# A change to a kernel

A Trainium2 kernel in Tile for eight cores. Each change is traced through the code before it is run; then its result is given, and at the end why.

## The inputs

From the reference program:

~~~python
kernel_name = 'mk_seq_preln_d1_jaxref_r4_785af5'
~~~

The reference program's inputs, by name, type and shape, before any split over the cores:

~~~text
L0_attn_x: bfloat16 [32, 512, 256]
L0_attn_Wq: bfloat16 [256, 256]
L0_attn_Wk: bfloat16 [256, 256]
L0_attn_Wv: bfloat16 [256, 256]
L0_attn_Wu: bfloat16 [256, 256]
L0_attn_bu: bfloat16 [256]
L0_ffn_W_r: bfloat16 [256, 256]
L0_ffn_W_k: bfloat16 [256, 256]
L0_ffn_W_v: bfloat16 [256, 256]
L0_ffn_mu_r: bfloat16 [256]
L0_ffn_mu_k: bfloat16 [256]
~~~

## The kernel

This version passes the check below.

~~~python
import numpy as np
from concourse import bass, mybir
BF = mybir.dt.bfloat16
F32 = mybir.dt.float32
ACT = mybir.ActivationFunctionType
ALU = mybir.AluOpType
NB = 4
T = 512
C = 256
NCORES = 8
def input_shard_spec():
    return {"L0_attn_x": (("core_a", "core_b", "hbm"), None, None)}
def _np_bf16(a):
    return a.astype(mybir.dt.np(BF))
def kernel(tc, ins, outs):
    nc = tc.nc
    x_d = ins["L0_attn_x"]
    out_d = outs[0]
    half = 128
    theta = (1.0 / 10000.0 ** (np.arange(half, dtype=np.float32) / np.float32(half))).astype(np.float32)
    ang = theta[:, None] * np.arange(T, dtype=np.float32)[None, :]
    cs_np = np.stack([np.cos(ang), np.sin(ang)], axis=1).astype(np.float32)
    cs_d = nc.inline_tensor(_np_bf16(cs_np.reshape(128, 2 * T)), name="rope_cs")
    id_d = nc.inline_tensor(_np_bf16(np.eye(128, dtype=np.float32)), name="ident")
    ET = mybir.EngineType
    from contextlib import ExitStack
    with ExitStack() as es:
        const = es.enter_context(tc.tile_pool(name="const", bufs=1))
        wk = es.enter_context(tc.tile_pool(name="wk", bufs=2))
        wkp = es.enter_context(tc.tile_pool(name="wkp", bufs=5))
        ps_s = es.enter_context(tc.tile_pool(name="ps_s", bufs=3, space=bass.MemoryType.PSUM))
        ps_av = es.enter_context(tc.tile_pool(name="ps_av", bufs=1, space=bass.MemoryType.PSUM))
        ps_m = es.enter_context(tc.tile_pool(name="ps_m", bufs=1, space=bass.MemoryType.PSUM))
        every = const.tile([128, 2 * NB, NCORES, 2 * C], BF, name="every")
        cc_ = es.enter_context(tc.collective(replica_groups=[list(range(8))], shared_outs=[every[:]], sems=2 * NB))
        es.enter_context(tc.manual_schedule(engines={ET.PE, ET.Activation, ET.DVE, ET.Pool, ET.SP}))
        def mt(shape, dt, name):
            return ps_m.tile(shape, dt, tag="m", name=name)
        def st_(shape, dt, name):
            return ps_s.tile(shape, dt, tag="s", name=name)
        xt = [const.tile([128, 4, C], BF, name=f"x{b}") for b in range(NB)]
        ident = const.tile([128, 128], BF, name="identb")
        cs = const.tile([128, 2, T], BF, name="cs")
        def load_x(b, t0, t1):
            nc.sync.dma_start(out=xt[b][:, t0:t1, :],
                              in_=x_d[b, 128 * t0:128 * t1].rearrange("(a p) c -> p a c", p=128))
        def load_w(name, perm, eng):
            w = const.tile([128, 2, C], BF, name="w_" + name)
            src = ins[name]
            pat = "(p a) c -> p a c" if perm else "(a p) c -> p a c"
            eng.dma_start(out=w[:], in_=src[:, :].rearrange(pat, a=2))
            return w
        load_x(0, 0, 2)
        w_q = load_w("L0_attn_Wq", True, nc.scalar)
        nc.scalar.dma_start(out=ident[:], in_=id_d[:, :])
        w_k = load_w("L0_attn_Wk", True, nc.scalar)
        load_x(0, 2, 4)
        nc.sync.dma_start(out=cs[:].rearrange("p a t -> p (a t)"), in_=cs_d[:, :])
        w_v = load_w("L0_attn_Wv", False, nc.sync)
        mhalf = const.tile([128, 4], F32, name="mhalf")
        nc.gpsimd.memset(mhalf[:], -0.5)
        qk = [const.tile([128, 4, 2, T], BF, name=f"qk{i}") for i in range(2)]
        va = [const.tile([128, 4, 16, 17], BF, name=f"va{i}") for i in range(2)]
        nc.vector.memset(qk[0][:].rearrange("p a b t -> p (a b t)").bitcast(F32), 0.0)
        nc.gpsimd.memset(va[0][:, :, :, 16:17], 1.0)
        late = {}
        def late_loads():
            for b in range(1, NB):
                load_x(b, 0, 4)
            late["w_u"] = load_w("L0_attn_Wu", False, nc.sync)
            late["wf_r"] = load_w("L0_ffn_W_r", False, nc.sync)
            late["wf_k"] = load_w("L0_ffn_W_k", False, nc.sync)
            late["wf_v"] = load_w("L0_ffn_W_v", False, nc.sync)
            mu = const.tile([128, 2, 2], F32, name="mu")
            nc.gpsimd.dma_start(out=mu[:, 0, :], in_=ins["L0_ffn_mu_r"][:].rearrange("(a p) -> p a", p=128))
            nc.gpsimd.dma_start(out=mu[:, 1, :], in_=ins["L0_ffn_mu_k"][:].rearrange("(a p) -> p a", p=128))
            bu = const.tile([128, C], F32, name="bu")
            nc.gpsimd.dma_start(out=bu[:], in_=ins["L0_attn_bu"][:].unsqueeze(0).broadcast_to([128, C]))
            omu = const.tile([128, 2, 2], F32, name="omu")
            nc.gpsimd.memset(qk[1][:].rearrange("p a b t -> p (a b t)").bitcast(F32), 0.0)
            nc.gpsimd.memset(va[1][:, :, :, 16:17], 1.0)
            nc.gpsimd.tensor_scalar(out=omu[:], in0=mu[:], scalar1=-1.0, scalar2=1.0, op0=ALU.mult, op1=ALU.add)
            late["mu"], late["bu"], late["omu"] = mu, bu, omu
        def transpose_w(w, p):
            for cc in range(2):
                for dd in range(2):
                    nc.tensor.transpose(p[:, cc, dd * 128:(dd + 1) * 128], w[:, dd, cc * 128:(cc + 1) * 128], ident[:])
        def wt_tile(name):
            return const.tile([128, 2, C], BF, name="wt_" + name)
        ffw = {}
        def ffn_u():
            p = mt([128, 2, C], BF, "pw")
            transpose_w(late["w_u"], p)
            ffw["u"] = wt_tile("u")
            nc.vector.tensor_copy(ffw["u"][:], p[:])
        def ffn_mu(key, i):
            p = mt([128, 2, C], BF, "pw")
            transpose_w(late["wf_" + key], p)
            a, bb = wt_tile(key + "a"), wt_tile(key + "b")
            for cc in range(2):
                nc.vector.tensor_scalar_mul(a[:, cc, :], p[:, cc, :], late["mu"][:, i, cc:cc + 1])
                nc.vector.tensor_scalar_mul(bb[:, cc, :], p[:, cc, :], late["omu"][:, i, cc:cc + 1])
            ffw[key + "a"], ffw[key + "b"] = a, bb
        def ffn_v():
            p = mt([128, 2, C], BF, "pw")
            transpose_w(late["wf_v"], p)
            ffw["v"] = wt_tile("v2")
            nc.vector.tensor_scalar_mul(ffw["v"][:], p[:], 0.5)
        def ln_stats(src, n):
            st = wk.tile([128, n, 6], F32, tag=f"st{n}", name="st")
            mv = wk.tile([128, n, 2], F32, tag=f"mv{n}", name="mv")
            rs = wk.tile([128, n], F32, tag=f"rs{n}", name="rs")
            for i in range(n):
                nc.vector.bn_stats(out=st[:, i, :], in_=src[:, i, :])
            for i in range(n):
                nc.vector.bn_aggr(out=mv[:, i, :], in_=st[:, i, :])
            nc.gpsimd.tensor_scalar(out=rs[:], in0=mv[:, :, 1], scalar1=1e-5, scalar2=None, op0=ALU.add)
            nc.gpsimd.tensor_tensor(out=rs[:], in0=rs[:], in1=mhalf[:, :n], op=ALU.pow)
            return mv, rs
        def ln_apply(src, n, out, mv, rs):
            for i in range(n):
                nc.vector.tensor_scalar(out=out[:, i, :], in0=src[:, i, :], scalar1=mv[:, i, 0:1],
                                        scalar2=rs[:, i:i + 1], op0=ALU.subtract, op1=ALU.mult)
        state = {}
        xnT = [None] * NB
        xb = [None] * NB
        def pre_stats(b):
            state["mv"] = ln_stats(xt[b], 4)
        def pre_apply(b):
            xn = wk.tile([128, 4, C], BF, tag="xn", name="xn")
            state["xn"] = xn
            ln_apply(xt[b], 4, xn, *state["mv"])
            pre_xb(b)
        def pre_xb(b):
            xb[b] = wk.tile([128, 4, C], F32, tag="xb", name="xb")
            for t in range(4):
                nc.gpsimd.tensor_tensor(out=xb[b][:, t, :], in0=xt[b][:, t, :], in1=late["bu"][:], op=ALU.add)
        def pre_xnT(b):
            xn = state["xn"]
            p = mt([128, 2, T], BF, "pxt")
            for cc in range(2):
                for t in range(4):
                    nc.tensor.transpose(p[:, cc, t * 128:(t + 1) * 128], xn[:, t, cc * 128:(cc + 1) * 128], ident[:])
            xnT[b] = wk.tile([128, 2, T], BF, tag="xnT", name="xnT")
            nc.vector.tensor_copy(xnT[b][:], p[:])
        def proj(b, w_i, e, p, t0, t1, tt, tt0):
            wt = (wt_q, wt_k)[w_i]
            wtv = wt[:].rearrange("p a (e d) -> p a e d", e=2)
            n = t1 - t0
            for cc in range(2):
                nc.tensor.matmul(p, lhsT=wtv[:, cc, e, :], rhs=xnT[b][:, cc, t0:t1], start=(cc == 0), stop=(cc == 1))
            nc.vector.tensor_tensor(out=tt[:, w_i, 2 * e:2 * e + 2, tt0:tt0 + n],
                                    in0=p.unsqueeze(1).broadcast_to([128, 2, n]), in1=cs[:, :, t0:t1], op=ALU.mult)
        def pre_proj(b, w_i, e):
            if w_i == 0 and e == 0:
                state["tt"] = wk.tile([128, 2, 4, T], BF, tag="ropet", name="ropet")
            p = mt([128, T], F32, "pqk")
            proj(b, w_i, e, p[:], 0, T, state["tt"], 0)
        def rope(b, eng, tt, t0, t1, tag):
            n = t1 - t0
            re = wk.tile([128, 2, n], BF, tag="re" + tag, name="re")
            im = wk.tile([128, 2, n], BF, tag="im" + tag, name="im")
            eng.tensor_tensor(out=re[:], in0=tt[:, :, 0, :], in1=tt[:, :, 3, :], op=ALU.subtract)
            eng.tensor_tensor(out=im[:], in0=tt[:, :, 1, :], in1=tt[:, :, 2, :], op=ALU.add)
            for g in range(4):
                nc.sync.dma_start(out=qk[b % 2][0:128:4, g, :, t0:t1], in_=re[32 * g:32 * g + 32, :, :])
                nc.sync.dma_start(out=qk[b % 2][1:128:4, g, :, t0:t1], in_=im[32 * g:32 * g + 32, :, :])
        def pre_v(b, tp, p=None, eng=None):
            if p is None:
                p = mt([128, 2, C], F32, "pv")
            for t in range(2):
                tok = (2 * tp + t) * 128
                for cc in range(2):
                    nc.tensor.matmul(p[:, t, :], lhsT=xnT[b][:, cc, tok:tok + 128], rhs=wt_v[:, cc, :],
                                     start=(cc == 0), stop=(cc == 1))
            if eng is None:
                nc.vector.tensor_copy(va[b % 2][:, 2 * tp:2 * tp + 2, :, 0:16],
                                      p[:].rearrange("p t (h d) -> p t h d", d=16))
            else:
                nc.scalar.copy(va[b % 2][:, 2 * tp:2 * tp + 2, :, 0:16],
                               p[:].rearrange("p t (h d) -> p t h d", d=16))
        x2T = [None] * NB
        def post_at(u):
            at = state[("attn", u)]
            p = mt([128, 2, 256], BF, "pat")
            for cc in range(2):
                for t in range(2):
                    nc.tensor.transpose(p[:, cc, t * 128:(t + 1) * 128], at[:, t, cc * 128:(cc + 1) * 128], ident[:])
            atT = wk.tile([128, 2, 256], BF, tag="atT", name="atT")
            nc.vector.tensor_copy(atT[:], p[:])
            state[("atT", u)] = atT
        def post_wu(u):
            b, qh = divmod(u, 2)
            atT = state[("atT", u)]
            p2 = mt([128, 2, C], F32, "pwu")
            for t in range(2):
                for cc in range(2):
                    nc.tensor.matmul(p2[:, t, :], lhsT=atT[:, cc, t * 128:(t + 1) * 128], rhs=ffw["u"][:, cc, :],
                                     start=(cc == 0), stop=(cc == 1))
            x1 = wk.tile([128, 2, C], F32, tag="x1", name="x1")
            nc.vector.tensor_tensor(out=x1[:], in0=p2[:], in1=xb[b][:, 2 * qh:2 * qh + 2, :], op=ALU.add)
            state[("x1", u)] = x1
            state["mv2"] = ln_stats(x1, 2)
        def post_apply(u):
            x2n = wk.tile([128, 2, C], BF, tag="x2n", name="x2n")
            ln_apply(state[("x1", u)], 2, x2n, *state["mv2"])
            state["x2n"] = x2n
        def post_x2T(u):
            b, qh = divmod(u, 2)
            x2n = state["x2n"]
            p = mt([128, 2, 256], BF, "px2")
            for cc in range(2):
                for t in range(2):
                    nc.tensor.transpose(p[:, cc, t * 128:(t + 1) * 128], x2n[:, t, cc * 128:(cc + 1) * 128], ident[:])
            if qh == 0:
                x2T[b] = wk.tile([128, 2, 2 + T], BF, tag="x2T", name="x2T")
                nc.vector.memset(x2T[b][:, :, 0:2], 0.0)
            nc.vector.tensor_copy(x2T[b][:, :, 2 + 256 * qh:2 + 256 * qh + 256], p[:])
        def post_k(u, eng=None):
            b, qh = divmod(u, 2)
            o = 2 + 256 * qh
            xx = x2T[b]
            p = mt([128, 2, 256], F32, "pk")
            for f in range(2):
                i = 0
                for w, sh in (("ka", 0), ("kb", 1)):
                    for cc in range(2):
                        nc.tensor.matmul(p[:, f, :], lhsT=ffw[w][:, cc, f * 128:(f + 1) * 128],
                                         rhs=xx[:, cc, o - sh:o - sh + 256], start=(i == 0), stop=(i == 3))
                        i += 1
            rk = wk.tile([128, 2, 256], BF, tag="rk", name="rk")
            nc.vector.tensor_scalar_max(rk[:], p[:], 0.0)
            ks = wk.tile([128, 2, 256], BF, tag="ks", name="ks")
            (eng or nc.gpsimd).tensor_tensor(out=ks[:], in0=rk[:], in1=rk[:], op=ALU.mult)
            state[("ks", u)] = ks
        def post_r(u):
            b, qh = divmod(u, 2)
            o = 2 + 256 * qh
            xx = x2T[b]
            p2 = mt([128, 2, C], F32, "pr")
            for t in range(2):
                i = 0
                for w, sh in (("ra", 0), ("rb", 1)):
                    for cc in range(2):
                        s = o + 128 * t - sh
                        nc.tensor.matmul(p2[:, t, :], lhsT=xx[:, cc, s:s + 128], rhs=ffw[w][:, cc, :],
                                         start=(i == 0), stop=(i == 3))
                        i += 1
            state["pr"] = p2
        def post_tanh(u):
            th = wk.tile([128, 2, C], F32, tag="th", name="th")
            nc.scalar.activation(th[:], state["pr"][:], ACT.Tanh, scale=0.5)
            state[("th", u)] = th
        def post_v2(u):
            b, qh = divmod(u, 2)
            ks, th, x1 = state[("ks", u)], state[("th", u)], state[("x1", u)]
            p = mt([128, 2, C], F32, "pv2")
            for t in range(2):
                for f in range(2):
                    nc.tensor.matmul(p[:, t, :], lhsT=ks[:, f, t * 128:(t + 1) * 128], rhs=ffw["v"][:, f, :],
                                     start=(f == 0), stop=(f == 1))
            o = wk.tile([128, 2, C], F32, tag="o", name="o")
            nc.vector.scalar_tensor_tensor(out=o[:], in0=th[:], scalar=1.0, in1=p[:], op0=ALU.add, op1=ALU.mult)
            y = wk.tile([128, 2 * C], BF, tag="y", name="y")
            nc.vector.tensor_tensor(out=y[:], in0=o[:].rearrange("p a c -> p (a c)"),
                                    in1=x1[:].rearrange("p a c -> p (a c)"), op=ALU.add)
            cc_.remote_dma_broadcast_einops(every[:, u], y[:], remote_sem=cc_.sems[u], repeat="R p f -> S p R f")
        def store(u):
            b, qh = divmod(u, 2)
            cc_.wait_inc(cc_.sems[u], 16, acquire=[every[:, u]])
            for t in range(2):
                o0 = qh * 256 + t * 128
                nc.sync.dma_start(
                    out=out_d[:, o0:o0 + 128, :].rearrange("(r b) p c -> b p r c", b=NB)[b],
                    in_=every[:, u, :, t * C:(t + 1) * C])
        NSLOT = 8 * 2 * NB
        order = [(g, kp) for g in range(4) for kp in range(2)]
        s_tiles = {}
        p_tiles = {}
        def emit_S(k):
            u, i = divmod(k, 8)
            b, qh = divmod(u, 2)
            g, kp = order[i]
            tl = [st_([128, 2, 2, 256], F32, "s") for _ in range(2)]
            for kl in range(2):
                for j in range(4):
                    kc = 2 * kp + kl
                    nc.tensor.matmul(tl[j // 2][:, j % 2, kl, :],
                                     lhsT=qk[b % 2][32 * j:32 * j + 32, g, 1, kc * 128:(kc + 1) * 128],
                                     rhs=qk[b % 2][32 * j:32 * j + 32, g, 0, qh * 256:(qh + 1) * 256],
                                     start=(kl == 0), stop=(kl == 1), skip_group_check=True)
            s_tiles[k] = tl
        def emit_exp(k, h):
            p = wkp.tile([128, 2, 2, 256], BF, tag="p", name="p")
            nc.scalar.activation(p[:], s_tiles[k][h][:], ACT.Exp, scale=0.25)
            p_tiles[(k, h)] = p
        def emit_AV(k, hh):
            u, i = divmod(k, 8)
            b, qh = divmod(u, 2)
            g, kp = order[i]
            if i % 4 == 0 and hh == 0:
                state["av"] = ps_av.tile([128, 2, 8, 17], F32, tag="av", name="av")
            if i == 0 and hh == 0:
                state[("attn", u)] = wk.tile([128, 2, C], BF, tag="attn", name="attn")
            av = state["av"]
            p = p_tiles.pop((k, hh))
            for jj in range(2):
                j = 2 * hh + jj
                for kl in range(2):
                    for t in range(2):
                        first = i % 4 == 0 and j == 0 and kl == 0 and t == 0
                        last = i % 4 == 3 and j == 3 and kl == 1 and t == 1
                        nc.tensor.matmul(av[:, t, 4 * (g % 2) + j, :], lhsT=p[:, jj, kl, t * 128:(t + 1) * 128],
                                         rhs=va[b % 2][:, 2 * kp + kl, 4 * g + j, :], start=first, stop=last,
                                         skip_group_check=True)
            if i % 4 == 3 and hh == 1:
                rc = wk.tile([128, 2, 8, 1], F32, tag="rc", name="rc")
                nc.vector.reciprocal(rc[:], av[:, :, :, 16:17])
                hb = (g // 2) * 128
                nc.vector.tensor_tensor(
                    out=state[("attn", u)][:, :, hb:hb + 128].rearrange("p t (h d) -> p t h d", d=16),
                    in0=av[:, :, :, 0:16], in1=rc[:].broadcast_to([128, 2, 8, 16]), op=ALU.mult)
        jobs = {}
        def at(k, pos, fn):
            jobs.setdefault((k, pos), []).append(fn)
        def run(k, pos):
            for f in jobs.get((k, pos), []):
                f()
        for u in range(2 * NB):
            b, qh = divmod(u, 2)
            k0 = 8 * (u + 1)
            at(k0 + 1, "a", lambda u=u: post_at(u))
            at(k0 + 2, "a", lambda u=u: post_wu(u))
            at(k0 + 3, "a", lambda u=u: post_apply(u))
            at(k0 + 4, "a", lambda u=u: post_x2T(u))
            at(k0 + 5, "a", lambda u=u: post_k(u))
            at(k0 + 6, "a", lambda u=u: post_r(u))
            at(k0 + 6, "t", lambda u=u: post_tanh(u))
            at(k0 + 7, "a", lambda u=u: post_v2(u))
            at(k0 + 9, "b", lambda u=u: store(u))
        at(0, "b", late_loads)
        at(2, "a", ffn_u)
        at(3, "a", lambda: ffn_mu("r", 0))
        at(4, "a", lambda: ffn_mu("k", 1))
        at(5, "a", ffn_v)
        at(5, "b", lambda: pre_xb(0))
        for b in range(1, NB):
            k0 = 16 * (b - 1)
            at(k0 + 1, "b", lambda b=b: pre_stats(b))
            at(k0 + 2, "b", lambda b=b: pre_apply(b))
            at(k0 + 3, "b", lambda b=b: pre_xnT(b))
            at(k0 + 5, "b", lambda b=b: pre_proj(b, 0, 0))
            at(k0 + 6, "b", lambda b=b: pre_proj(b, 0, 1))
            at(k0 + 7, "b", lambda b=b: pre_proj(b, 1, 0))
            at(k0 + 8, "a", lambda b=b: pre_proj(b, 1, 1))
            at(k0 + 9, "b", lambda b=b: rope(b, nc.gpsimd, state["tt"], 0, T, "f"))
            at(k0 + 11, "a", lambda b=b: pre_v(b, 0))
            at(k0 + 12, "b", lambda b=b: pre_v(b, 1))
        pq = st_([128, 2, C], BF, "pwq")
        transpose_w(w_q, pq)
        wt_q = wt_tile("q")
        nc.scalar.copy(wt_q[:], pq[:])
        pk_ = st_([128, 2, C], BF, "pwk")
        transpose_w(w_k, pk_)
        wt_k = wt_tile("k")
        nc.scalar.copy(wt_k[:], pk_[:])
        wt_v = wt_tile("v")
        xnT[0] = wk.tile([128, 2, T], BF, tag="xnT", name="xnT")
        xn0 = wk.tile([128, 4, C], BF, tag="xn", name="xn")
        mvs = [ln_stats(xt[0][:, 2 * h:2 * h + 2, :], 2) for h in range(2)]
        for h in range(2):
            ln_apply(xt[0][:, 2 * h:2 * h + 2, :], 2, xn0[:, 2 * h:2 * h + 2, :], *mvs[h])
            p = mt([128, 2, 256], BF, "pxt")
            for cc in range(2):
                for t in range(2):
                    nc.tensor.transpose(p[:, cc, t * 128:(t + 1) * 128], xn0[:, 2 * h + t, cc * 128:(cc + 1) * 128], ident[:])
            nc.vector.tensor_copy(xnT[0][:, :, 256 * h:256 * h + 256], p[:])
            tt = wk.tile([128, 2, 4, 256], BF, tag="tth", name="tth")
            pp = st_([128, 4, 512], F32, "pqk") if False else None
            for w_i in range(2):
                pp = st_([128, 2, 512], F32, "pqk")
                for e in range(2):
                    proj(0, w_i, e, pp[:, e, 0:256], 256 * h, 256 * h + 256, tt, 0)
            rope(0, nc.vector, tt, 256 * h, 256 * h + 256, "h")
            if h == 0:
                pv = mt([128, 2, C], BF, "pwv")
                transpose_w(w_v, pv)
                nc.scalar.copy(wt_v[:], pv[:])
            pre_v(0, h, eng=nc.scalar)
        emit_S(0)
        emit_exp(0, 0)
        emit_exp(0, 1)
        for k in range(NSLOT + 10):
            if k + 1 < NSLOT:
                emit_S(k + 1)
                emit_exp(k + 1, 0)
            if 1 <= k <= NSLOT:
                emit_AV(k - 1, 1)
            run(k, "a")
            if k < NSLOT:
                emit_AV(k, 0)
            run(k, "b")
            run(k, "t")
            if k + 1 < NSLOT:
                emit_exp(k + 1, 1)
~~~

## The check

Each version is built for the chip and then run in the instruction-level simulator with its race detector on. The run must end, and the outputs must be finite and agree with the reference within bounds. A version can fail by a data race, a semaphore race, a deadlock, NaN or inf, wrong values, a read of memory that it has not written, or a refusal by the build. The simulator fills memory that was never written with NaN and refuses most reads of bytes that still belong to an earlier tile. Tile gives a tile its slot at its first write; tiles of one tag take their slots in the order in which the code first writes them, while other ready work may be reordered; a deadlock over slots is found when the kernel is built.

## Change 1, to the kernel above

~~~diff
--- before.py
+++ after.py
@@ -27,7 +27,7 @@
     with ExitStack() as es:
         const = es.enter_context(tc.tile_pool(name="const", bufs=1))
         wk = es.enter_context(tc.tile_pool(name="wk", bufs=2))
-        wkp = es.enter_context(tc.tile_pool(name="wkp", bufs=5))
+        wkp = es.enter_context(tc.tile_pool(name="wkp", bufs=10))
         ps_s = es.enter_context(tc.tile_pool(name="ps_s", bufs=3, space=bass.MemoryType.PSUM))
         ps_av = es.enter_context(tc.tile_pool(name="ps_av", bufs=1, space=bass.MemoryType.PSUM))
         ps_m = es.enter_context(tc.tile_pool(name="ps_m", bufs=1, space=bass.MemoryType.PSUM))
@@ -76,11 +76,9 @@
             nc.gpsimd.dma_start(out=mu[:, 1, :], in_=ins["L0_ffn_mu_k"][:].rearrange("(a p) -> p a", p=128))
             bu = const.tile([128, C], F32, name="bu")
             nc.gpsimd.dma_start(out=bu[:], in_=ins["L0_attn_bu"][:].unsqueeze(0).broadcast_to([128, C]))
-            omu = const.tile([128, 2, 2], F32, name="omu")
             nc.gpsimd.memset(qk[1][:].rearrange("p a b t -> p (a b t)").bitcast(F32), 0.0)
             nc.gpsimd.memset(va[1][:, :, :, 16:17], 1.0)
-            nc.gpsimd.tensor_scalar(out=omu[:], in0=mu[:], scalar1=-1.0, scalar2=1.0, op0=ALU.mult, op1=ALU.add)
-            late["mu"], late["bu"], late["omu"] = mu, bu, omu
+            late["mu"], late["bu"] = mu, bu
         def transpose_w(w, p):
             for cc in range(2):
                 for dd in range(2):
@@ -93,14 +91,11 @@
             transpose_w(late["w_u"], p)
             ffw["u"] = wt_tile("u")
             nc.vector.tensor_copy(ffw["u"][:], p[:])
-        def ffn_mu(key, i):
+        def ffn_plain(key):
             p = mt([128, 2, C], BF, "pw")
             transpose_w(late["wf_" + key], p)
-            a, bb = wt_tile(key + "a"), wt_tile(key + "b")
-            for cc in range(2):
-                nc.vector.tensor_scalar_mul(a[:, cc, :], p[:, cc, :], late["mu"][:, i, cc:cc + 1])
-                nc.vector.tensor_scalar_mul(bb[:, cc, :], p[:, cc, :], late["omu"][:, i, cc:cc + 1])
-            ffw[key + "a"], ffw[key + "b"] = a, bb
+            ffw[key] = wt_tile("f" + key)
+            nc.vector.tensor_copy(ffw[key][:], p[:])
         def ffn_v():
             p = mt([128, 2, C], BF, "pw")
             transpose_w(late["wf_v"], p)
@@ -143,28 +138,30 @@
                     nc.tensor.transpose(p[:, cc, t * 128:(t + 1) * 128], xn[:, t, cc * 128:(cc + 1) * 128], ident[:])
             xnT[b] = wk.tile([128, 2, T], BF, tag="xnT", name="xnT")
             nc.vector.tensor_copy(xnT[b][:], p[:])
-        def proj(b, w_i, e, p, t0, t1, tt, tt0):
+        def proj(b, w_i, e, p, t0, t1):
             wt = (wt_q, wt_k)[w_i]
             wtv = wt[:].rearrange("p a (e d) -> p a e d", e=2)
+            for cc in range(2):
+                nc.tensor.matmul(p, lhsT=wtv[:, cc, e, :], rhs=xnT[b][:, cc, t0:t1], start=(cc == 0), stop=(cc == 1))
+        def pre_proj(b, w_i, e):
+            if e == 0:
+                state[("tt", w_i)] = wk.tile([128, 4, T], BF, tag="ropet", name="ropet")
+            p = mt([128, T], F32, "pqk")
+            proj(b, w_i, e, p[:], 0, T)
+            eo = wk.tile([128, T], BF, tag="eo", name="eo")
+            nc.vector.tensor_copy(eo[:], p[:])
+            nc.vector.tensor_tensor(out=state[("tt", w_i)][:, 2 * e:2 * e + 2, :],
+                                    in0=eo[:].unsqueeze(1).broadcast_to([128, 2, T]), in1=cs[:], op=ALU.mult)
+        def rope(b, w0, w1, eng_re, eng_im, tt, t0, t1, tag, q2=None):
             n = t1 - t0
-            for cc in range(2):
-                nc.tensor.matmul(p, lhsT=wtv[:, cc, e, :], rhs=xnT[b][:, cc, t0:t1], start=(cc == 0), stop=(cc == 1))
-            nc.vector.tensor_tensor(out=tt[:, w_i, 2 * e:2 * e + 2, tt0:tt0 + n],
-                                    in0=p.unsqueeze(1).broadcast_to([128, 2, n]), in1=cs[:, :, t0:t1], op=ALU.mult)
-        def pre_proj(b, w_i, e):
-            if w_i == 0 and e == 0:
-                state["tt"] = wk.tile([128, 2, 4, T], BF, tag="ropet", name="ropet")
-            p = mt([128, T], F32, "pqk")
-            proj(b, w_i, e, p[:], 0, T, state["tt"], 0)
-        def rope(b, eng, tt, t0, t1, tag):
-            n = t1 - t0
-            re = wk.tile([128, 2, n], BF, tag="re" + tag, name="re")
-            im = wk.tile([128, 2, n], BF, tag="im" + tag, name="im")
-            eng.tensor_tensor(out=re[:], in0=tt[:, :, 0, :], in1=tt[:, :, 3, :], op=ALU.subtract)
-            eng.tensor_tensor(out=im[:], in0=tt[:, :, 1, :], in1=tt[:, :, 2, :], op=ALU.add)
+            pool = wk if tag == "f" else const
+            re = pool.tile([128, w1 - w0, n], BF, tag="re" + tag, name="re")
+            im = pool.tile([128, w1 - w0, n], BF, tag="im" + tag, name="im")
+            eng_re.tensor_tensor(out=re[:], in0=tt[:, :, 0, :], in1=tt[:, :, 3, :], op=ALU.subtract)
+            eng_im.tensor_tensor(out=im[:], in0=tt[:, :, 1, :], in1=tt[:, :, 2, :], op=ALU.add)
             for g in range(4):
-                nc.sync.dma_start(out=qk[b % 2][0:128:4, g, :, t0:t1], in_=re[32 * g:32 * g + 32, :, :])
-                nc.sync.dma_start(out=qk[b % 2][1:128:4, g, :, t0:t1], in_=im[32 * g:32 * g + 32, :, :])
+                for r, (t_, q_) in enumerate(((re, nc.sync), (im, q2 or nc.sync))):
+                    q_.dma_start(out=qk[b % 2][r:128:4, g, w0:w1, t0:t1], in_=t_[32 * g:32 * g + 32, :, :])
         def pre_v(b, tp, p=None, eng=None):
             if p is None:
                 p = mt([128, 2, C], F32, "pv")
@@ -215,37 +212,45 @@
             if qh == 0:
                 x2T[b] = wk.tile([128, 2, 2 + T], BF, tag="x2T", name="x2T")
                 nc.vector.memset(x2T[b][:, :, 0:2], 0.0)
-            nc.vector.tensor_copy(x2T[b][:, :, 2 + 256 * qh:2 + 256 * qh + 256], p[:])
-        def post_k(u, eng=None):
-            b, qh = divmod(u, 2)
             o = 2 + 256 * qh
             xx = x2T[b]
+            nc.vector.tensor_copy(xx[:, :, o:o + 256], p[:])
+            dx = wk.tile([128, 2, 256], BF, tag="dx", name="dx")
+            state["dx"] = dx
+            nc.gpsimd.tensor_tensor(out=dx[:], in0=xx[:, :, o:o + 256], in1=xx[:, :, o - 1:o + 255], op=ALU.subtract)
+            xk = wk.tile([128, 2, 256], BF, tag="xk", name="xk")
+            xr = wk.tile([128, 2, 256], BF, tag="xr", name="xr")
+            state[("xk", u)], state[("xr", u)] = xk, xr
+            for cc in range(2):
+                nc.gpsimd.tensor_scalar(out=xr[:, cc, :], in0=dx[:, cc, :], scalar1=late["mu"][:, 0, cc:cc + 1],
+                                        scalar2=None, op0=ALU.mult)
+            nc.gpsimd.tensor_tensor(out=xr[:], in0=xr[:], in1=xx[:, :, o - 1:o + 255], op=ALU.add)
+        def post_xk(u):
+            b, qh = divmod(u, 2)
+            o = 2 + 256 * qh
+            dx, xx, xk = state["dx"], x2T[b], state[("xk", u)]
+            for cc in range(2):
+                nc.vector.scalar_tensor_tensor(out=xk[:, cc, :], in0=dx[:, cc, :], scalar=late["mu"][:, 1, cc:cc + 1],
+                                               in1=xx[:, cc, o - 1:o + 255], op0=ALU.mult, op1=ALU.add)
+        def post_k(u):
+            xk = state[("xk", u)]
             p = mt([128, 2, 256], F32, "pk")
             for f in range(2):
-                i = 0
-                for w, sh in (("ka", 0), ("kb", 1)):
-                    for cc in range(2):
-                        nc.tensor.matmul(p[:, f, :], lhsT=ffw[w][:, cc, f * 128:(f + 1) * 128],
-                                         rhs=xx[:, cc, o - sh:o - sh + 256], start=(i == 0), stop=(i == 3))
-                        i += 1
+                for cc in range(2):
+                    nc.tensor.matmul(p[:, f, :], lhsT=ffw["k"][:, cc, f * 128:(f + 1) * 128],
+                                     rhs=xk[:, cc, :], start=(cc == 0), stop=(cc == 1))
+            ks = wk.tile([128, 2, 256], BF, tag="ks", name="ks")
             rk = wk.tile([128, 2, 256], BF, tag="rk", name="rk")
             nc.vector.tensor_scalar_max(rk[:], p[:], 0.0)
-            ks = wk.tile([128, 2, 256], BF, tag="ks", name="ks")
-            (eng or nc.gpsimd).tensor_tensor(out=ks[:], in0=rk[:], in1=rk[:], op=ALU.mult)
+            nc.vector.tensor_tensor(out=ks[:], in0=rk[:], in1=rk[:], op=ALU.mult)
             state[("ks", u)] = ks
         def post_r(u):
-            b, qh = divmod(u, 2)
-            o = 2 + 256 * qh
-            xx = x2T[b]
+            xr = state[("xr", u)]
             p2 = mt([128, 2, C], F32, "pr")
             for t in range(2):
-                i = 0
-                for w, sh in (("ra", 0), ("rb", 1)):
-                    for cc in range(2):
-                        s = o + 128 * t - sh
-                        nc.tensor.matmul(p2[:, t, :], lhsT=xx[:, cc, s:s + 128], rhs=ffw[w][:, cc, :],
-                                         start=(i == 0), stop=(i == 3))
-                        i += 1
+                for cc in range(2):
+                    nc.tensor.matmul(p2[:, t, :], lhsT=xr[:, cc, 128 * t:128 * t + 128], rhs=ffw["r"][:, cc, :],
+                                     start=(cc == 0), stop=(cc == 1))
             state["pr"] = p2
         def post_tanh(u):
             th = wk.tile([128, 2, C], F32, tag="th", name="th")
@@ -275,12 +280,15 @@
                     in_=every[:, u, :, t * C:(t + 1) * C])
         NSLOT = 8 * 2 * NB
         order = [(g, kp) for g in range(4) for kp in range(2)]
+        order0 = [(g, kp) for kp in range(2) for g in range(4)]
+        def gk(k):
+            return order0[k] if k < 8 else order[k % 8]
         s_tiles = {}
         p_tiles = {}
         def emit_S(k):
             u, i = divmod(k, 8)
             b, qh = divmod(u, 2)
-            g, kp = order[i]
+            g, kp = gk(k)
             tl = [st_([128, 2, 2, 256], F32, "s") for _ in range(2)]
             for kl in range(2):
                 for j in range(4):
@@ -297,29 +305,35 @@
         def emit_AV(k, hh):
             u, i = divmod(k, 8)
             b, qh = divmod(u, 2)
-            g, kp = order[i]
-            if i % 4 == 0 and hh == 0:
+            g, kp = gk(k)
+            if (g % 2, kp, hh) == (0, 0, 0):
                 state["av"] = ps_av.tile([128, 2, 8, 17], F32, tag="av", name="av")
-            if i == 0 and hh == 0:
-                state[("attn", u)] = wk.tile([128, 2, C], BF, tag="attn", name="attn")
+                if g == 0:
+                    state[("attn", u)] = wk.tile([128, 2, C], BF, tag="attn", name="attn")
             av = state["av"]
             p = p_tiles.pop((k, hh))
             for jj in range(2):
                 j = 2 * hh + jj
                 for kl in range(2):
                     for t in range(2):
-                        first = i % 4 == 0 and j == 0 and kl == 0 and t == 0
-                        last = i % 4 == 3 and j == 3 and kl == 1 and t == 1
+                        first = (g % 2, kp, j, kl, t) == (0, 0, 0, 0, 0)
+                        last = (g % 2, kp, j, kl, t) == (1, 1, 3, 1, 1)
                         nc.tensor.matmul(av[:, t, 4 * (g % 2) + j, :], lhsT=p[:, jj, kl, t * 128:(t + 1) * 128],
                                          rhs=va[b % 2][:, 2 * kp + kl, 4 * g + j, :], start=first, stop=last,
                                          skip_group_check=True)
-            if i % 4 == 3 and hh == 1:
+            if (g % 2, kp, hh) == (1, 1, 1):
                 rc = wk.tile([128, 2, 8, 1], F32, tag="rc", name="rc")
                 nc.vector.reciprocal(rc[:], av[:, :, :, 16:17])
                 hb = (g // 2) * 128
                 nc.vector.tensor_tensor(
                     out=state[("attn", u)][:, :, hb:hb + 128].rearrange("p t (h d) -> p t h d", d=16),
                     in0=av[:, :, :, 0:16], in1=rc[:].broadcast_to([128, 2, 8, 16]), op=ALU.mult)
+        av_plan = {k: ([], [(k - 1, 1), (k, 0)]) for k in range(NSLOT + 1)}
+        for k in range(4, NSLOT + 1, 4):
+            av_plan[k] = ([(k - 1, 1)], [(k, 0)] if k < NSLOT else [])
+        av_plan.update({0: ([], [(0, 0)]), 1: ([], [(0, 1), (1, 0)]), 2: ([], [(1, 1)]), 3: ([], []), 4: ([], [(4, 0)]),
+                        5: ([], [(4, 1), (5, 0)]), 6: ([(5, 1)], [(2, 0), (2, 1)]),
+                        7: ([], [(3, 0), (3, 1), (6, 0)]), 8: ([(6, 1), (7, 0), (7, 1)], [(8, 0)])})
         jobs = {}
         def at(k, pos, fn):
             jobs.setdefault((k, pos), []).append(fn)
@@ -327,35 +341,37 @@
             for f in jobs.get((k, pos), []):
                 f()
         for u in range(2 * NB):
-            b, qh = divmod(u, 2)
             k0 = 8 * (u + 1)
             at(k0 + 1, "a", lambda u=u: post_at(u))
             at(k0 + 2, "a", lambda u=u: post_wu(u))
-            at(k0 + 3, "a", lambda u=u: post_apply(u))
+            at(k0 + 3, "c", lambda u=u: post_apply(u))
             at(k0 + 4, "a", lambda u=u: post_x2T(u))
-            at(k0 + 5, "a", lambda u=u: post_k(u))
-            at(k0 + 6, "a", lambda u=u: post_r(u))
-            at(k0 + 6, "t", lambda u=u: post_tanh(u))
-            at(k0 + 7, "a", lambda u=u: post_v2(u))
-            at(k0 + 9, "b", lambda u=u: store(u))
+            at(k0 + 5, "c", lambda u=u: post_xk(u))
+            at(k0 + 6, "a", lambda u=u: post_k(u))
+            at(k0 + 7, "a", lambda u=u: post_r(u))
+            at(k0 + 7, "t", lambda u=u: post_tanh(u))
+            at(k0 + 8, "b", lambda u=u: post_v2(u))
+            at(k0 + 11, "b", lambda u=u: store(u))
         at(0, "b", late_loads)
-        at(2, "a", ffn_u)
-        at(3, "a", lambda: ffn_mu("r", 0))
-        at(4, "a", lambda: ffn_mu("k", 1))
-        at(5, "a", ffn_v)
+        at(4, "a", ffn_u)
+        at(5, "a", lambda: ffn_plain("k"))
+        at(6, "a", lambda: ffn_plain("r"))
+        at(7, "b", ffn_v)
         at(5, "b", lambda: pre_xb(0))
         for b in range(1, NB):
             k0 = 16 * (b - 1)
-            at(k0 + 1, "b", lambda b=b: pre_stats(b))
-            at(k0 + 2, "b", lambda b=b: pre_apply(b))
-            at(k0 + 3, "b", lambda b=b: pre_xnT(b))
-            at(k0 + 5, "b", lambda b=b: pre_proj(b, 0, 0))
-            at(k0 + 6, "b", lambda b=b: pre_proj(b, 0, 1))
-            at(k0 + 7, "b", lambda b=b: pre_proj(b, 1, 0))
-            at(k0 + 8, "a", lambda b=b: pre_proj(b, 1, 1))
-            at(k0 + 9, "b", lambda b=b: rope(b, nc.gpsimd, state["tt"], 0, T, "f"))
-            at(k0 + 11, "a", lambda b=b: pre_v(b, 0))
-            at(k0 + 12, "b", lambda b=b: pre_v(b, 1))
+            d = 3 if b == 1 else 0
+            at(k0 + d, "c", lambda b=b: pre_stats(b))
+            at(k0 + 1 + d, "c", lambda b=b: pre_apply(b))
+            at(k0 + 3 + d, "b", lambda b=b: pre_xnT(b))
+            at(k0 + 4 + d, "b", lambda b=b: pre_proj(b, 0, 0))
+            at(k0 + 5 + d, "b", lambda b=b: pre_proj(b, 0, 1))
+            at(k0 + 5 + d, "b", lambda b=b: rope(b, 0, 1, nc.gpsimd, nc.gpsimd, state[("tt", 0)][:].unsqueeze(1), 0, T, "f"))
+            at(k0 + 7 + d, "b", lambda b=b: pre_proj(b, 1, 0))
+            at(k0 + 8 + d, "a", lambda b=b: pre_proj(b, 1, 1))
+            at(k0 + 8 + d, "b", lambda b=b: rope(b, 1, 2, nc.gpsimd, nc.vector, state[("tt", 1)][:].unsqueeze(1), 0, T, "f"))
+            at(k0 + 11, "b", lambda b=b: pre_v(b, 0))
+            at(k0 + 13, "a", lambda b=b: pre_v(b, 1))
         pq = st_([128, 2, C], BF, "pwq")
         transpose_w(w_q, pq)
         wt_q = wt_tile("q")
@@ -368,37 +384,50 @@
         xnT[0] = wk.tile([128, 2, T], BF, tag="xnT", name="xnT")
         xn0 = wk.tile([128, 4, C], BF, tag="xn", name="xn")
         mvs = [ln_stats(xt[0][:, 2 * h:2 * h + 2, :], 2) for h in range(2)]
-        for h in range(2):
+        def half_xnT(h):
             ln_apply(xt[0][:, 2 * h:2 * h + 2, :], 2, xn0[:, 2 * h:2 * h + 2, :], *mvs[h])
             p = mt([128, 2, 256], BF, "pxt")
             for cc in range(2):
                 for t in range(2):
                     nc.tensor.transpose(p[:, cc, t * 128:(t + 1) * 128], xn0[:, 2 * h + t, cc * 128:(cc + 1) * 128], ident[:])
             nc.vector.tensor_copy(xnT[0][:, :, 256 * h:256 * h + 256], p[:])
-            tt = wk.tile([128, 2, 4, 256], BF, tag="tth", name="tth")
-            pp = st_([128, 4, 512], F32, "pqk") if False else None
-            for w_i in range(2):
-                pp = st_([128, 2, 512], F32, "pqk")
-                for e in range(2):
-                    proj(0, w_i, e, pp[:, e, 0:256], 256 * h, 256 * h + 256, tt, 0)
-            rope(0, nc.vector, tt, 256 * h, 256 * h + 256, "h")
-            if h == 0:
-                pv = mt([128, 2, C], BF, "pwv")
-                transpose_w(w_v, pv)
-                nc.scalar.copy(wt_v[:], pv[:])
-            pre_v(0, h, eng=nc.scalar)
+        def half_proj(h, w_i, alloc, tt):
+            for e in range(2):
+                pp = alloc([128, 256], F32, "pqk")
+                proj(0, w_i, e, pp[:], 256 * h, 256 * h + 256)
+                nc.vector.tensor_tensor(out=tt[:, 2 * e:2 * e + 2, :], in0=pp[:].unsqueeze(1).broadcast_to([128, 2, 256]),
+                                        in1=cs[:, :, 256 * h:256 * h + 256], op=ALU.mult)
+        def second_half(w_i):
+            tt = const.tile([128, 1, 4, 256], BF, tag="tth1", name="tth1")
+            half_proj(1, w_i, mt, tt[:, 0])
+            rope(0, w_i, w_i + 1, nc.vector, nc.vector, tt, 256, 512, "h1")
+        half_xnT(0)
+        tt0 = const.tile([128, 2, 4, 256], BF, name="tth0")
+        half_proj(0, 0, st_, tt0[:, 0])
+        half_proj(0, 1, st_, tt0[:, 1])
+        rope(0, 0, 2, nc.vector, nc.vector, tt0, 0, 256, "h0", q2=nc.scalar)
+        pv = mt([128, 2, C], BF, "pwv")
+        transpose_w(w_v, pv)
+        nc.scalar.copy(wt_v[:], pv[:])
+        pre_v(0, 0, eng=nc.scalar)
         emit_S(0)
         emit_exp(0, 0)
         emit_exp(0, 1)
-        for k in range(NSLOT + 10):
+        half_xnT(1)
+        at(0, "a", lambda: second_half(1))
+        at(1, "a", lambda: second_half(0))
+        at(2, "a", lambda: pre_v(0, 1))
+        for k in range(NSLOT + 12):
             if k + 1 < NSLOT:
                 emit_S(k + 1)
                 emit_exp(k + 1, 0)
-            if 1 <= k <= NSLOT:
-                emit_AV(k - 1, 1)
+            pa, pb = av_plan.get(k, ([], []))
+            for w in pa:
+                emit_AV(*w)
+            run(k, "c")
             run(k, "a")
-            if k < NSLOT:
-                emit_AV(k, 0)
+            for w in pb:
+                emit_AV(*w)
             run(k, "b")
             run(k, "t")
             if k + 1 < NSLOT:
~~~

### Trace

1. The hunks, in order.
- `wkp` goes from 5 to 10 buffers (tag "p", 2048 B each).
- `omu` is removed. `ffn_mu` becomes `ffn_plain`, giving `ffw["k"]` and `ffw["r"]`.
- `proj` loses its multiply. `pre_proj` gains `eo` and one `ropet` tile per weight. `rope` takes a weight range, two engines, a second queue and a const pool.
- `post_x2T` builds `dx` and `xr` on Pool. `post_xk` is new. `post_k` and `post_r` halve their matmuls.
- `order0`, `gk` and `av_plan` reorder unit 0.
- Job slots move, position "c" is added, and the loop runs to `NSLOT + 12`.
- The prologue splits batch 0. Its second token half runs inside slots 0 to 2, with tags "tth1", "reh1", "imh1" in const.

2. SBUF sum in bytes. Const holds: every 65536, x 8192, ident 256, cs 2048, seven weights 7168, mhalf and mu 32, qk 16384, va 4352, bu 1024, seven `wt_` tiles 7168, tth0 4096, tth1 2048, h0 pair 2048, h1 pair 1024. Total 121376.
One wk buffer is 33056: statistics 216, xn 2048, xb 4096, xnT 2048, ropet 4096, re/im 2048, atT 1024, x1 2048, x2n 1024, x2T 2056, dx/xk/xr 3072, rk/ks 2048, th 2048, o 2048, y 1024, attn 1024, eo 1024, rc 64. Two make 66112.
With wkp 20480 the sum is 207968. The Trainium skill's SBUF page leaves about 208 KiB, so about 4,800 B remain before padding. The same sum for the old version is 206960, because tth, the wider ropet and the extra wt tiles go away. Growth is 1008 B. It fits.

3. PSUM. `ps_s` is 3 slots of 4 KiB (6 banks), `ps_av` 1, `ps_m` 1: eight banks. The new `[128, 256]` F32 tiles are 1 KiB inside existing slots.

4. Does unit 0 multiply the right pieces? `order0` gives k=0..3 as kp=0, g=0..3, and k=4..7 as kp=1. The plan runs (0,0); (0,1),(1,0); (1,1); nothing; (4,0); (4,1),(5,0); (5,1), then (2,0),(2,1); (3,0),(3,1),(6,0); (6,1),(7,0),(7,1), then (8,0).
Heads of g=0,1 are complete at (5,1), where `(g % 2, kp, hh) == (1, 1, 1)` divides them out. (2,0) takes a new `av`, and (7,1) closes g=2,3. Each of the 16 pieces appears once.
A middle trip, k=12: (11,1) before the jobs, (12,0) after. At k=64, (63,1) only. Every `p_tiles.pop` follows its exp.

5. `start=first` fires only on the first matmul in the `av` bank. By the skill's PSUM page that clears the bank's bits, and the later columns then overwrite once and accumulate. (4,x) therefore adds to (0,x), since no second start comes between them. The new `av` at (2,0) waits for DVE's two reads after (5,1), which need nothing later on PE.

6. Do ten "p" slots suffice? At exp(7,0), in k=6, 14 tiles have been written and seven released in code order: (0,x), (1,x), (4,x), (5,0). Seven are live. Even under strict rotation, tile 14 would wait for (2,0), whose AV follows S(7) and (5,1) on PE. S(7) reuses score slots already read by exp(5,1) and exp(6,0). No cycle.

7. Are K, Q and V of the second half there in time? S(0) to S(3) read `kc` 0 and 1 and query tokens 0..255, all from h0. S(4), issued at k=3, needs K tokens 256..511, from `second_half(1)` at k=0, rope range 1:2, index 1 = K. S(8), at k=7, needs Q's half from k=1. AV(4,0), at k=4, needs va chunks 2 and 3 from `pre_v(0, 1)` at k=2. `half_xnT(1)` precedes the loop. Writers precede readers.

8. The one-buffer tags "tth1", "reh1", "imh1" are used twice. The second DVE write waits for DVE reads and for SP's DMAs of k=0. Those DMAs precede `late_loads` on SP and for their data need only DVE results already issued. The `im` DMAs for h0 on `nc.scalar` come before exp(0,0) and for their data wait for DVE alone. This closes.

9. Shapes. `tt[:, 0]` is [128, 4, 256]; `state[("tt", 0)][:].unsqueeze(1)` is [128, 1, 4, 512]; in the calls with one weight `re` is [128, 1, n] and the destination `qk[..., w0:w1, t0:t1]` is [32, 1, n]. `eo` broadcasts to [128, 2, 512] against `cs`. They match.

10. The `xb` tag has two buffers. `pre_apply(1)` at k=4 makes xb[1] first, and `pre_xb(0)` at k=5 makes xb[0]. `pre_apply(2)` now sits at 17 "c", while xb[0] is last read by `post_wu(1)` at 18 "a". Does Pool stall for ever? The third tile takes whichever slot becomes free; xb[0] frees at 18.
Strict rotation would instead wait for xb[1] at k=34, beyond Pool work that leads there. But the old code had the same order, xb[1] at k=2 and xb[0] at k=5, and would then have locked too; slots come from a free pool.
What remains is whether DVE reaches its 18 "a" add without Pool's later work. The `ln_apply` at 17 uses `rs` that Pool made at 16 "c"; `post_at(1)` is PE and DVE; `post_wu` adds before its statistics go to Pool. The wait ends. xb[3] at 33 waits for the read at 34 in the same way.

11. `pr` in the one-slot "m" tag: `post_r` at k0+7 "a", `post_tanh` at "t", with `pre_proj(2, 1, 0)` between them at k=23 "b". PE waits for ACT's tanh; ACT first needs only S(24), already issued on PE. No cycle. The old code had this pattern at k=22.

12. Mixing. The old pair sums mu·x + (1−mu)·shift through two scaled weights. The new one forms shift + mu·(x − shift) in `xr` (index 0) and `xk` (index 1). Channels lie on partitions, as `mu[:, i, cc]` does. Columns `o - 1` read the zeroed column 1 for qh=0 and column 257, written by the earlier unit, for qh=1. The extra bf16 roundings are small.
All operands of the Pool operations are in SBUF. Every DVE input starts at partition 0, so the cross-quadrant hang condition is absent. An odd bf16 offset is element-aligned.

13. Lifetimes. `dx`, `xk`, `xr` return eight slots later with two buffers. `ks` is written at k0+6 and read at k0+8, as is `th` from k0+7. `x1(u)` is read at k0+8, before x1(u+2) at k0+18. qk[0] for b=2 is written from k=21, after S(15) at k=14; va[0] from k=27, after AV(15,1) at k=16. For b=1, qk[1] is done by 11, va[1] by 13, before S(16) at k=15.

14. The end. The last `post_v2` is at 72 and the last `store` at 75; `range(76)` includes it. SP waits in `store(0)` at k=19 for sends issued at 16, which rest on no later SP work on any core. Each semaphore still has one send and one wait.

15. Forecast: no failing access found. The riskiest new one is xb[2] written before the code reaches the last read of xb[0]; the add in `post_wu(1)` frees that slot without Pool. The residual risks are the tight SBUF total and a slot cycle missed. A pass is expected.

Verdict before the run: it passes the check (chance of passing: 82 in 100).

### Result

The version passed the check.

## Why change 1 passed

A near version deadlocked:

~~~text
concourse.bass_interp.DeadlockException: Deadlock detected!
Tile wt_k_462 (needed by I-463, InstTensorCopy from kernel.py::98) is waiting for a slot of tag 'wt_k' (without tag= or offset=, a tile's tag is its name) of pool 'const' (bufs=1); all of that tag's slots are held by wt_k_154.
Tile pw_510 (needed by I-511, InstMatmult from kernel.py::85) is waiting for a slot of tag 'm' of pool 'ps_m' (bufs=1); all of that tag's slots are held by pw_457.
If the tiles on a line above must be live at the same time, raise bufs= for their tag or give some of them another tag.
[cut]
~~~

From that version to this one (the hunks that bear on the fault; 5 others are left out):

~~~diff
--- before.py
+++ after.py
@@ -95,5 +95,5 @@
             p = mt([128, 2, C], BF, "pw")
             transpose_w(late["wf_" + key], p)
-            ffw[key] = wt_tile(key)
+            ffw[key] = wt_tile("f" + key)
             nc.vector.tensor_copy(ffw[key][:], p[:])
         def ffn_v():
~~~

The easiest place to break is the name of the new weight tile. `wt_tile` allocates `name="wt_" + name` from `const`, which has `bufs=1`. The near version's `ffw[key] = wt_tile(key)` with key "k" asks for `wt_k`, the name already used by the prologue's `wt_k = wt_tile("k")`. The message says a tile's tag is its name, so the two share one slot.

The prologue's tile is read by `proj` for every batch, last in `pre_proj(3, 1, 1)` at k=40. The copy in `ffn_plain("k")` comes at k=5. The message shows the cycle: `wt_k_462`, needed by I-463, an InstTensorCopy, waits for `wt_k_154`. Meanwhile `pw_457`, likely the transpose result which that copy must read, keeps the only slot of tag 'm'. `pw_510`, likely the tile of `ffn_plain("r")`, therefore waits, and the later `pre_proj` matmuls also need that slot, so the old `wt_k` is never released.

`wt_tile("f" + key)` gives `wt_fk` and `wt_fr`, which nothing else uses, so neither allocation waits. The slot rule comes from the message, the names and reads from the code. The near version was refused while building, so no program existed to reach a chip.

The trace in hindsight. The forecast was right, but no step asked whether two `wt_` tiles share a name. Step 2 counted "seven `wt_` tiles 7168", which is right (q, k, v, u, fk, fr, v2, each 1024 B) only because those names differ; it left that unsaid. The steps that carried the pass are the slot and order checks, 6, 8 and 10. Step 10's "slots come from a free pool" was inferred from the old version's equal order; the pass agrees with it. The result settles the doubts named at the end: the 207968 B sum fits, and the build finds no slot cycle.

To carry over. When a change allocates a tile by a computed name in a `bufs=1` pool, write out every name that the helper can form. If one repeats, check that the earlier tile's last read does not depend on the later tile's first write.
